# A change to a kernel

A Trainium2 kernel in Tile for eight cores. Each change is traced through the code before it is run; then its result is given, and at the end why.

## The inputs

From the reference program:

~~~python
kernel_name = 'mk_adaln_d1_jaxref_r4_8fd093'
~~~

The reference program's inputs, by name, type and shape, before any split over the cores:

~~~text
L0_attn_x: bfloat16 [4, 2048, 256]
L0_attn_Wq_down: bfloat16 [256, 1024]
L0_attn_Wk_down: bfloat16 [256, 1024]
L0_attn_Wv_down: bfloat16 [256, 1024]
L0_attn_Wq_up_c: bfloat16 [64, 8]
L0_attn_Wq_up_e: bfloat16 [64, 8]
L0_attn_Wk_up_c: bfloat16 [64, 8]
L0_attn_Wk_up_e: bfloat16 [64, 8]
L0_attn_Wv_up: bfloat16 [64, 16]
L0_attn_Wc: bfloat16 [256, 256]
L0_ffn_gate_w: bfloat16 [12, 256]
L0_ffn_expert_bias: bfloat16 [12]
L0_ffn_w1: bfloat16 [8, 512, 256]
L0_ffn_w2: bfloat16 [8, 256, 512]
L0_c: bfloat16 [4, 256]
L0_wmod: bfloat16 [256, 1536]
~~~

## The kernel

This version passes the check below.

~~~python
import contextlib
import numpy as np
import ml_dtypes
import concourse.bass as bass
import concourse.tile as tile
from concourse import mybir
F32 = mybir.dt.float32
BF = mybir.dt.bfloat16
F16 = mybir.dt.float16
I32 = mybir.dt.int32
ACT = mybir.ActivationFunctionType
ALU = mybir.AluOpType
AX = mybir.AxisListType
PS = bass.MemoryType.PSUM
SHIFT = 45.0
DEN_MAX = 1e30
NSUB = 32
NP = "L0_attn_"
CH = [(0, 256), (256, 256), (512, 256), (768, 128), (896, 128)]
LAG = 4
DVE_BUDGET = 750.0
BUDGET = [900.0, 950.0, 850.0, 500.0, 500.0]
GAP = "gap"
def input_shard_spec():
    e8 = ("core_a", "core_b", "hbm")
    return {
        "L0_attn_x": (("core_a", "core_b"), None, None),
        "L0_c": (("core_a", "core_b"), None),
        "L0_ffn_w1": (e8, None, None),
        "L0_ffn_w2": (e8, None, None),
    }
def _tables():
    bf = ml_dtypes.bfloat16
    inv = (1.0 / 10000.0 ** (np.arange(0, 8, 2, dtype=np.float32) / 8)).astype(np.float32)
    fr = np.arange(2048, dtype=np.float32)[:, None] * inv[None, :]
    emb = np.concatenate([fr, fr], -1)
    cos, sin = np.cos(emb), np.sin(emb)
    r = np.arange(64)
    tk = np.zeros((2, 32, 2048), np.float32)
    cq = np.zeros((2, 32, 1024), np.float32)
    sq = np.zeros((2, 32, 1024), np.float32)
    mask = np.zeros((2, 128, 64), np.float32)
    maskq = np.zeros((2, 128, 256), np.float32)
    big = float(ml_dtypes.finfo(bf).max)
    for p in range(2):
        pos = np.concatenate([np.concatenate([128 * w + 2 * r + p, 128 * w + 2 * r + 1 - p]) for w in range(16)])
        tk[p, 0:8] = 1.0
        tk[p, 8:16] = cos[pos].T
        tk[p, 16:24] = sin[pos].T
        tk[p, 24] = 1.0
        own = 2 * np.arange(1024) + p
        cq[p, 0:8] = 0.25
        cq[p, 8:16] = 0.25 * cos[own].T
        cq[p, 16:24] = 0.25 * cos[own].T
        sq[p, 8:16] = 0.25 * sin[own].T
        sq[p, 16:24] = 0.25 * sin[own].T
        maskq[p] = np.where(pos[None, :256] <= own[:128, None], 0.0, -1e30)
        mask[p, :64] = np.where(r[:, None] <= r[None, :], big, 0.0)
        mask[p, 64:] = np.where(r[:, None] <= r[None, :] + p - 1, big, 0.0)
    tri = np.zeros((128, NSUB), np.float32)
    tri[:NSUB] = np.where(np.arange(NSUB)[None, :] <= np.arange(NSUB)[:, None], 0.0, -1e30)
    onec = np.zeros((128, 1), np.float32)
    onec[24::32] = 1.0
    rep = lambda a: np.tile(a, (1, 4, 1)).astype(np.float16)
    eye = np.eye(128, dtype=np.float32)
    return dict(tk=rep(tk), cq=rep(cq), sq=rep(sq), mask=mask.astype(bf), maskq=maskq, tri=tri, onec=onec,
                bsel=np.repeat(np.eye(4, dtype=np.float32), 32, 0).astype(np.float16), idb=eye.astype(bf), idh=eye.astype(np.float16))
def kernel(tc, ins, outs):
    nc = tc.nc
    out = outs[0]
    T = _tables()
    dram = {k: nc.inline_tensor(v, name="tab_" + k) for k, v in T.items()}
    par = nc.sync.snap(nc.sync.partition_id() % 2)
    PE, DVE, ACTE, POOL = nc.tensor, nc.vector, nc.scalar, nc.gpsimd
    def open_pools(st):
        e = st.enter_context
        return (e(tc.tile_pool(name="work", bufs=2)), e(tc.tile_pool(name="pt", bufs=LAG + 5)), e(tc.tile_pool(name="sps", bufs=3, space=PS)),
                e(tc.tile_pool(name="aps", bufs=1, space=PS)), e(tc.tile_pool(name="mps", bufs=1, space=PS)))
    with contextlib.ExitStack() as es:
        es.enter_context(tc.manual_schedule())
        cp = es.enter_context(tc.tile_pool(name="const", bufs=1))
        es2 = contextlib.ExitStack()
        wp, pp, sps, aps, mps = open_pools(es2)
        pend = []
        tail = [False]
        rot = {"i": 0, "f": 0, "ffn": False}
        def bank(i, dt):
            return mps.tile([128, 512 if dt == F32 else 1024], dt, name=f"b{i}")
        def flush_pend():
            while pend:
                f, k = pend.pop(0)
                f(k)
        def mm_ps(dt=F32, hold=False):
            rot["i"] += 1
            i = rot["i"] % 4
            if rot.get(i) and pend:
                flush_pend()
            rot[i] = hold
            return bank(i, dt)
        def f1_ps():
            if tail[0]:
                return big_ps()
            return mm_ps(F32, True)
        def big_ps(dt=F32):
            return sps.tile([128, 512 if dt == F32 else 1024], dt, name="s")
        xin = ins[NP + "x"][0]
        xw = xin.rearrange("(w i two) c -> two i w c", two=2, i=64)
        X = cp.tile([128, 16, 256], BF, name="X")
        def load_x(a, b):
            nc.sync.dma_start(out=X[0:64, a:b, :], in_=xw[bass.ds(par, 1), :, a:b, :].squeeze(0))
            nc.sync.dma_start(out=X[64:128, a:b, :], in_=xw[bass.ds(1 - par, 1), :, a:b, :].squeeze(0))
        pro = contextlib.ExitStack()
        prp = pro.enter_context(tc.tile_pool(name="pro", bufs=1))
        load_x(0, 4)
        cT = cp.tile([128, 2], BF, name="cT")
        ACTE.dma_start(out=cT[:], in_=ins["L0_c"].rearrange("o (h p) -> p (o h)", p=128), allow_slow_non_contiguous=True)
        idb = cp.tile([128, 128], BF, name="idb")
        ACTE.dma_start(out=idb[:], in_=dram["idb"][:, :])
        wu = {}
        wd = {}
        wmod = cp.tile([128, 2, 1536], BF, name="wmod")
        wmv = ins["L0_wmod"].rearrange("(h p) l -> p h l", p=128)
        def load_wu(n, eng):
            d = 16 if n == "v_up" else 8
            wu[n] = prp.tile([128, d], BF, name="wu" + n)
            eng.dma_start(out=wu[n][0:64, :], in_=ins[f"{NP}W{n}"][:, :])
            eng.dma_start(out=wu[n][64:128, :], in_=ins[f"{NP}W{n}"][:, :])
        def load_wd(n):
            wd[n] = prp.tile([128, 2, 1024], BF, name="wd" + n)
            nc.sync.dma_start(out=wd[n][:], in_=ins[f"{NP}W{n}_down"].rearrange("(h p) l -> p h l", p=128))
        load_wu("k_up_c", POOL)
        load_wu("k_up_e", POOL)
        load_wu("q_up_c", POOL)
        load_wu("q_up_e", POOL)
        load_wd("k")
        load_wd("q")
        nc.sync.dma_start(out=wmod[:, :, 0:512], in_=wmv[:, :, 0:512])
        idh = cp.tile([128, 128], F16, name="idh")
        nc.sync.dma_start(out=idh[:], in_=dram["idh"][:, :])
        tk = cp.tile([128, 2048], F16, name="tk")
        cq = cp.tile([128, 1024], F16, name="cq")
        sq = cp.tile([128, 1024], F16, name="sq")
        mask = cp.tile([128, 64], BF, name="mask")
        tri = cp.tile([128, NSUB], F32, name="tri")
        onec = cp.tile([128, 1], F32, name="onec")
        bsel = cp.tile([128, 4], F16, name="bsel")
        def load_tab(t, n, a, b):
            nc.sync.dma_start(out=t[:, a:b], in_=dram[n][bass.ds(par, 1), :, a:b].squeeze(0))
        nc.sync.dma_start(out=onec[:], in_=dram["onec"][:, :])
        nc.sync.dma_start(out=bsel[:], in_=dram["bsel"][:, :])
        load_tab(tk, "tk", 0, 512)
        load_tab(cq, "cq", 0, 256)
        load_tab(sq, "sq", 0, 256)
        load_wd("v")
        load_wu("v_up", nc.sync)
        nc.sync.dma_start(out=tri[:], in_=dram["tri"][:, :])
        load_tab(mask, "mask", 0, 64)
        load_x(4, 8)
        load_tab(tk, "tk", 512, 1024)
        load_tab(cq, "cq", 256, 512)
        load_tab(sq, "sq", 256, 512)
        w1n = cp.tile([128, 4, 256], BF, name="w1n")
        nc.sync.dma_start(out=w1n[:], in_=ins["L0_ffn_w1"][0].rearrange("(b p) c -> p b c", p=128))
        w2n = cp.tile([128, 2, 512], BF, name="w2n")
        nc.sync.dma_start(out=w2n[:], in_=ins["L0_ffn_w2"][0].rearrange("(b p) f -> p b f", p=128))
        nc.sync.dma_start(out=wmod[:, :, 512:1536], in_=wmv[:, :, 512:1536])
        load_x(8, 16)
        load_tab(tk, "tk", 1024, 2048)
        load_tab(cq, "cq", 512, 1024)
        load_tab(sq, "sq", 512, 1024)
        XO = cp.tile([128, 8, 256], BF, name="XO")
        nc.sync.dma_start(out=XO[:], in_=xin.rearrange("(j r two) c -> two r j c", two=2, r=128)[bass.ds(par, 1)].squeeze(0))
        wc = cp.tile([128, 2, 256], BF, name="wc")
        nc.sync.dma_start(out=wc[:], in_=ins[NP + "Wc"].rearrange("(h p) l -> p h l", p=128))
        gw = cp.tile([12, 256], BF, name="gw")
        nc.sync.dma_start(out=gw[:], in_=ins["L0_ffn_gate_w"][:, :])
        eb = cp.tile([128, 12], BF, name="eb")
        nc.sync.dma_start(out=eb[:], in_=ins["L0_ffn_expert_bias"][:].partition_broadcast(128))
        bd = {}
        spec = {"ka": (32, [(0, "k_up_c", 0), (8, "k_up_e", 0), (16, "k_up_e", 1)]),
                "qa": (32, [(0, "q_up_c", 0), (8, "q_up_e", 0), (16, "q_up_e", 0)]),
                "qb": (32, [(8, "q_up_e", 1), (16, "q_up_e", 1)]),
                "v": (16, [(0, "v_up", 0)])}
        for vn, (width, _) in spec.items():
            bd[vn] = prp.tile([128, 2 * width], F16, name="bd" + vn)
            POOL.memset(bd[vn][:], 0.0)
        def bd_fill(vn):
            width, parts = spec[vn]
            for hh in range(2):
                sl = slice(64 * hh, 64 * hh + 64)
                for (off, src, rot) in parts:
                    s = wu[src]
                    o = bd[vn][sl, hh * width + off:hh * width + off + s.shape[1]]
                    if not rot:
                        POOL.tensor_copy(out=o, in_=s[sl, :])
                    else:
                        ov = o.rearrange("p (i two) -> p i two", two=2)
                        sv = s[sl, :].rearrange("p (i two) -> p i two", two=2)
                        POOL.tensor_scalar(out=ov[:, :, 0], in0=sv[:, :, 1], scalar1=-1.0, scalar2=None, op0=ALU.mult)
                        POOL.tensor_copy(out=ov[:, :, 1], in_=sv[:, :, 0])
        for vn in ("ka", "qa", "qb"):
            bd_fill(vn)
        kblk = [cp.tile([128, 4 * NSUB], F16, name=f"kblk{g}") for g in range(4)]
        mzs = [cp.tile([128, 4, 128], F16, name=f"mz{i}") for i in range(2)]
        for m in mzs:
            POOL.memset(m[:], 0.0)
        Z = [cp.tile([128, 4, 256], F16, name=f"Z{i}") for i in range(6)]
        bd_fill("v")
        zer = cp.tile([128, 272], BF, name="zer")
        POOL.memset(zer[:], 0.0)
        V = cp.tile([128, 16, 16, 17], BF, name="V")
        POOL.memset(V[:, :, :, 16:17], 1.0)
        for z in Z:
            POOL.memset(z[:], 0.0)
        th0 = wp.tile([128, 2], F32, name="th0")
        ACTE.activation(th0[:], cT[:], ACT.Tanh, scale=0.5)
        DVE.scalar_tensor_tensor(out=th0[:], in0=th0[:], scalar=1.0, in1=cT[:], op0=ALU.add, op1=ALU.mult)
        sc = cp.tile([128, 2], BF, name="sc")
        DVE.tensor_scalar(out=sc[:], in0=th0[:], scalar1=0.5, scalar2=None, op0=ALU.mult)
        modc = cp.tile([128, 4, 2], F32, name="modc")
        def mod_cols(ks, ms):
            ps = mm_ps()
            for k, m in zip(ks, ms):
                for h in range(2):
                    for kk in range(2):
                        PE.matmul(ps[:, 2 * k + h:2 * k + h + 1], wmod[:, kk, m * 256 + h * 128:m * 256 + h * 128 + 128], sc[:, kk:kk + 1], start=kk == 0, stop=kk == 1)
            k0 = ks[0]
            DVE.tensor_scalar(out=modc[:, k0, :], in0=ps[:, 2 * k0:2 * k0 + 2], scalar1=0.0, scalar2=None, op0=ALU.add)
            DVE.tensor_scalar(out=modc[:, k0 + 1, :], in0=ps[:, 2 * k0 + 2:2 * k0 + 4], scalar1=1.0, scalar2=None, op0=ALU.add)
        def rsqrt(dst, src, n, eng=None):
            eng = eng or DVE
            v = wp.tile([128, n], F32, name=f"rs_v{n}")
            DVE.tensor_scalar(out=v[:], in0=src, scalar1=1e-5, scalar2=None, op0=ALU.add)
            y = wp.tile([128, n], I32, name=f"rs_y{n}")
            DVE.tensor_scalar(out=y[:], in0=v[:].bitcast(I32), scalar1=1, scalar2=None, op0=ALU.arith_shift_right)
            DVE.tensor_scalar(out=y[:], in0=y[:], scalar1=-1.0, scalar2=float(0x5F3759DF), op0=ALU.mult, op1=ALU.add)
            yf = y[:].bitcast(F32)
            t = wp.tile([128, n], F32, name=f"rs_t{n}")
            if eng is POOL:
                DVE.tensor_scalar(out=v[:], in0=v[:], scalar1=-0.5, scalar2=None, op0=ALU.mult)
            for it in range(2):
                o = dst if it == 1 else yf
                eng.tensor_tensor(out=t[:], in0=yf, in1=yf, op=ALU.mult)
                if eng is POOL:
                    POOL.tensor_tensor(out=t[:], in0=t[:], in1=v[:], op=ALU.mult)
                    POOL.tensor_scalar(out=t[:], in0=t[:], scalar1=1.5, scalar2=None, op0=ALU.add)
                    POOL.tensor_tensor(out=o, in0=t[:], in1=yf, op=ALU.mult)
                else:
                    DVE.scalar_tensor_tensor(out=t[:], in0=t[:], scalar=-0.5, in1=v[:], op0=ALU.mult, op1=ALU.mult)
                    DVE.scalar_tensor_tensor(out=o, in0=t[:], scalar=1.5, in1=yf, op0=ALU.add, op1=ALU.mult)
        hT = cp.tile([128, 2, 16, 128], F16, name="hT")
        lnt = {}
        def ln_stats(a, b, eng=None):
            n = b - a
            st = wp.tile([128, n, 6], F32, name=f"st{n}")
            mv = wp.tile([128, n, 2], F32, name=f"mv{n}")
            for w in range(n):
                if w % 2 == 0:
                    yield (0, 680, "")
                DVE.bn_stats(out=st[:, w, :], in_=X[:, a + w, :])
            yield GAP
            for w in range(n):
                DVE.bn_aggr(out=mv[:, w, :], in_=st[:, w, :])
            rstd = wp.tile([128, n], F32, name=f"rstd{n}")
            rsqrt(rstd[:], mv[:, :, 1], n, eng or POOL)
            for w in range(n):
                lnt[a + w] = (mv[:, w, 0:1], rstd[:, w:w + 1])
            yield GAP
            yield GAP
        zt = {}
        def ln_z(i, eng=None):
            z = wp.tile([128, 256], F16, name="z", bufs=6)
            (eng or DVE).tensor_scalar(out=z[:], in0=X[:, i, :], scalar1=lnt[i][0], scalar2=lnt[i][1], op0=ALU.subtract, op1=ALU.mult)
            zt[i] = z
        def ln_t(a, ps):
            for w in range(4):
                for h in range(2):
                    PE.transpose(ps[:, h * 512 + w * 128:h * 512 + w * 128 + 128], zt[a + w][:, h * 128:h * 128 + 128], idh[:])
        def ln_h(a, h, ps, dve=False):
            if dve:
                DVE.tensor_scalar(out=hT[:, h, a:a + 4, :].rearrange("p a b -> p (a b)"), in0=ps[:, h * 512:h * 512 + 512], scalar1=modc[:, 1, h:h + 1], scalar2=modc[:, 0, h:h + 1], op0=ALU.mult, op1=ALU.add)
                return
            ACTE.activation(hT[:, h, a:a + 4, :].rearrange("p a b -> p (a b)"), ps[:, h * 512:h * 512 + 512], ACT.Identity, bias=modc[:, 0, h:h + 1], scale=modc[:, 1, h:h + 1])
        dT = {}
        def fold_t(n, eng_copy):
            dT[n] = prp.tile([128, 8, 256], F16, name="wdT" + n)
            for i in range(2):
                ps = big_ps(BF)
                for b in range(4):
                    for h in range(2):
                        PE.transpose(ps[:, b * 256 + h * 128:b * 256 + h * 128 + 128], wd[n][:, h, (4 * i + b) * 128:(4 * i + b) * 128 + 128], idb[:])
                eng_copy(out=dT[n][:, 4 * i:4 * i + 4, :].rearrange("p a b -> p (a b)"), in_=ps[:])
        weff = {}
        def fold_m(vn, n, eng_copy):
            width = spec[vn][0]
            weff[vn] = cp.tile([128, 2, 16 * width], F16, name="weff" + vn)
            for h in range(2):
                ps = big_ps()
                for b in range(8):
                    PE.matmul(ps[:, b * 2 * width:(b + 1) * 2 * width], dT[n][:, b, h * 128:h * 128 + 128], bd[vn][:], start=True, stop=True)
                eng_copy(out=weff[vn][:, h, :], in_=ps[:, 0:16 * width])
        act_copy = lambda out, in_: ACTE.copy(out, in_)
        dve_copy = lambda out, in_: DVE.tensor_copy(out=out, in_=in_)
        kT = [cp.tile([128, 16, 128], F16, name=f"kT{g}") for g in range(4)]
        qT = [cp.tile([128, 1024], F16, name=f"qT{g}") for g in range(4)]
        def k_proj(g, a, b):
            n = 128 * (b - a)
            ps = mm_ps()
            for h in range(2):
                PE.matmul(ps[:, 0:n], weff["ka"][:, h, g * 128:g * 128 + 128], hT[:, h, a:b, :], start=h == 0, stop=h == 1)
            DVE.scalar_tensor_tensor(out=kT[g][:, a:b, :].rearrange("p a b -> p (a b)"), in0=ps[:, 0:n], scalar=onec[:], in1=tk[:, 128 * a:128 * b], op0=ALU.add, op1=ALU.mult)
        def v_proj(w2):
            ps = mm_ps()
            for w in range(2):
                for h in range(2):
                    PE.matmul(ps[:, w * 256:w * 256 + 256], hT[:, h, 2 * w2 + w, :], weff["v"][:, h, :], start=h == 0, stop=h == 1)
            ACTE.copy(V[:, 2 * w2:2 * w2 + 2, :, 0:16], ps[:].rearrange("p (w h d) -> p w h d", w=2, h=16))
        def kblk_fill(g):
            POOL.tensor_tensor(out=kblk[g][:].rearrange("p (e k) -> p e k", e=4), in0=kT[g][:, 0, 0:NSUB].unsqueeze(1).to_broadcast([128, 4, NSUB]),
                               in1=bsel[:].unsqueeze(2).to_broadcast([128, 4, NSUB]), op=ALU.mult)
        mzi = [0]
        def q_steps(g, q0, w):
            cs = slice(q0, q0 + w)
            nj = w // 128
            yield (1.03 * w, 1.25 * w, "m")
            pa = mm_ps()
            for h in range(2):
                PE.matmul(pa[:, 0:w], weff["qa"][:, h, g * 128:g * 128 + 128], hT[:, h, q0 // 64:(q0 + w) // 64, 0:64], start=h == 0, stop=h == 1)
            ta = wp.tile([128, 256], F16, name="ta")
            DVE.tensor_tensor(out=ta[:, 0:w], in0=pa[:, 0:w], in1=cq[:, cs], op=ALU.mult)
            yield (1.03 * w, 1.9 * w, "m")
            pb = mm_ps()
            for h in range(2):
                PE.matmul(pb[:, 0:w], weff["qb"][:, h, g * 128:g * 128 + 128], hT[:, h, q0 // 64:(q0 + w) // 64, 0:64], start=h == 0, stop=h == 1)
            tb = wp.tile([128, 256], F16, name="tb")
            DVE.tensor_tensor(out=tb[:, 0:w], in0=pb[:, 0:w], in1=sq[:, cs], op=ALU.mult)
            DVE.tensor_tensor(out=qT[g][:, cs], in0=ta[:, 0:w], in1=tb[:, 0:w], op=ALU.add)
            for _ in range(4):
                yield GAP
            yield (60 * nj, 300 + 180 * nj, "m")
            ps = mm_ps()
            for j in range(nj):
                PE.matmul(ps[:, j * 4 * NSUB:(j + 1) * 4 * NSUB], qT[g][:, q0 + 128 * j:q0 + 128 * j + 128], kblk[g][:], start=True, stop=True)
            mx = wp.tile([128, 4, 4], F32, name="mx")
            src = ps[:, 0:nj * 4 * NSUB].rearrange("p (j h k) -> p j h k", j=nj, h=4)
            if q0 == 0:
                tm = wp.tile([128, 4, NSUB], F32, name="tm")
                DVE.tensor_tensor(out=tm[:], in0=src[:, 0], in1=tri[:].unsqueeze(1).to_broadcast([128, 4, NSUB]), op=ALU.add)
                DVE.tensor_reduce(out=mx[:, 1:nj, :], in_=src[:, 1:nj], axis=AX.X, op=ALU.max)
                DVE.tensor_reduce(out=mx[:, 0, :], in_=tm[:], axis=AX.X, op=ALU.max)
            else:
                DVE.tensor_reduce(out=mx[:, 0:nj, :], in_=src, axis=AX.X, op=ALU.max)
            mz = mzs[mzi[0] % 2]
            mzi[0] += 1
            DVE.tensor_scalar(out=mz[:, 0:nj, :].rearrange("p j (h r) -> p j h r", r=32)[:, :, :, 24], in0=mx[:, 0:nj, :], scalar1=SHIFT, scalar2=-1.0, op0=ALU.add, op1=ALU.mult)
            for _ in range(4):
                yield GAP
            yield (60 * nj, 1.25 * w, "m")
            psr = mm_ps()
            for j in range(nj):
                PE.matmul(psr[:, j * 128:j * 128 + 128], mz[:, j, :], idh[:], start=True, stop=True)
            DVE.tensor_tensor(out=qT[g][:, cs], in0=qT[g][:, cs], in1=psr[:, 0:w], op=ALU.add)
            z_rows(g, q0)
        def z_rows(g, q0):
            zt_ = [Z[i] for i in ZB[q0, g]]
            zmap[q0, g] = zt_
            for hf, z in enumerate(zt_):
                for e in range(4):
                    a = q0 + 256 * hf
                    nc.sync.dma_start(out=z[32 * e:32 * e + 32, e, :], in_=qT[g][32 * e:32 * e + 32, a:a + 256])
        zmap = {}
        ZB = {(q0, g): ((4 * k + g) % 6,) for k, q0 in enumerate((0, 256, 512, 768)) for g in range(4)}
        def prep(g, ka, kb, q0, w):
            for a in range(ka, kb, 4):
                b = min(a + 4, kb)
                yield (131 * (b - a), 165 * (b - a) + 0, "m")
                k_proj(g, a, b)
                if a == 0:
                    kblk_fill(g)
            yield from q_steps(g, q0, w)
        def drain(gen):
            for _ in gen:
                pass
        drain(ln_stats(0, 4, DVE))
        for i in range(4):
            ln_z(i)
        fold_t("k", act_copy)
        fold_t("q", act_copy)
        mod_cols((0, 1), (0, 1))
        pz = mm_ps(F16)
        ln_t(0, pz)
        fold_m("ka", "k", dve_copy)
        for h in range(2):
            ln_h(0, h, pz, True)
        fold_m("qa", "q", act_copy)
        fold_m("qb", "q", act_copy)
        first = [prep(g, 0, 4, 0, 256) for g in range(4)]
        def adv(g):
            r = GAP
            while r == GAP:
                r = next(first[g], None)
            while r is not None and r != GAP:
                r = next(first[g], None)
        adv(0)
        adv(1)
        fold_t("v", act_copy)
        adv(0)
        adv(0)
        adv(2)
        fold_m("v", "v", act_copy)
        adv(1)
        adv(1)
        for w2 in range(2):
            v_proj(w2)
        WO = cp.tile([128, 2048], BF, name="WO")
        WT = cp.tile([128, 8, 2048], BF, name="WT")
        w1T = WT[:, :, 0:1024].rearrange("p e (h f) -> p e h f", h=2)
        w2T = WT[:, :, 1024:2048].rearrange("p e (b d) -> p e b d", b=4)
        pro.close()
        def expert_t():
            yield (550, 1130, "m")
            ps = mm_ps(BF)
            for h in range(2):
                for b in range(4):
                    PE.transpose(ps[:, h * 512 + b * 128:h * 512 + b * 128 + 128], w1n[:, b, h * 128:h * 128 + 128], idb[:])
            DVE.tensor_copy(out=WO[:, 0:1024], in_=ps[:])
            yield GAP
            yield (550, 1130, "m")
            ps = mm_ps(BF)
            for b in range(4):
                for h in range(2):
                    PE.transpose(ps[:, b * 256 + h * 128:b * 256 + h * 128 + 128], w2n[:, h, b * 128:b * 128 + 128], idb[:])
            DVE.tensor_copy(out=WO[:, 1024:2048], in_=ps[:])
            for p in range(4):
                ws = slice(512 * p, 512 * p + 512)
                with tc.collective(replica_groups=[list(range(8))], shared_outs=[WT[:, :, ws]], sems=1) as cc:
                    (recv,) = cc.sems
                    inc = cc.remote_dma_broadcast_einops(WT[:, :, ws], WO[:, ws], remote_sem=recv, repeat="R p f -> S p R f")
                    cc.wait_inc(recv, inc, acquire=[WT[:, :, ws]])
                for _ in range(6):
                    yield GAP
            done.add("exp")
        cst = {}
        def consts():
            yield (250, 300, "m")
            scb = cp.tile([128, 2, 128], BF, name="scb")
            for h in range(2):
                DVE.tensor_copy(out=scb[:, h, :], in_=sc[:, h:h + 1].to_broadcast([128, 128]))
            mod_cols((2, 3), (3, 4))
            yield GAP
            def gate_bc(m, nm):
                ps = mm_ps()
                for kk in range(2):
                    PE.matmul(ps[:, 0:256], scb[:, kk, :], wmod[:, kk, m * 256:m * 256 + 256], start=kk == 0, stop=kk == 1)
                s = wp.tile([128, 256], F32, name="gsg", bufs=1)
                g = cp.tile([128, 256], F32, name=nm)
                a = wp.tile([128, 256], F32, name="gab", bufs=1)
                DVE.tensor_scalar(out=s[:], in0=ps[:, 0:256], scalar1=0.0, scalar2=2.0, op0=ALU.is_ge, op1=ALU.mult)
                DVE.tensor_scalar(out=g[:], in0=ps[:, 0:256], scalar1=-1.0, scalar2=None, op0=ALU.mult)
                DVE.scalar_tensor_tensor(out=a[:], in0=ps[:, 0:256], scalar=0.25, in1=g[:], op0=ALU.max, op1=ALU.max)
                DVE.scalar_tensor_tensor(out=g[:], in0=s[:], scalar=-1.0, in1=a[:], op0=ALU.add, op1=ALU.mult)
                cst[nm] = g
            yield (270, 1300, "m")
            gate_bc(5, "gb")
            gbh = cp.tile([128, 256], BF, name="gbh")
            POOL.tensor_scalar(out=gbh[:], in0=cst["gb"][:], scalar1=0.5, scalar2=None, op0=ALU.mult)
            dg = cp.tile([128, 2, 256], F16, name="dg")
            POOL.memset(dg[:], 0.0)
            for h in range(2):
                POOL.tensor_tensor(out=dg[:, h, 128 * h:128 * h + 128], in0=idh[:], in1=cst["gb"][:, 128 * h:128 * h + 128], op=ALU.mult)
            cst["dg"] = dg
            yield GAP
            yield (270, 1300, "m")
            gate_bc(2, "ga")
            wcg = cp.tile([128, 2, 256], F16, name="wcg")
            POOL.tensor_tensor(out=wcg[:], in0=wc[:], in1=cst["ga"][:].unsqueeze(1).to_broadcast([128, 2, 256]), op=ALU.mult)
            cst["wcg"] = wcg
            yield GAP
            yield (100, 100, "m")
            gwT = cp.tile([128, 2, 12], F16, name="gwT")
            ps = mm_ps(BF)
            for h in range(2):
                PE.transpose(ps[:, h * 16:h * 16 + 12], gw[:, h * 128:h * 128 + 128], idb[0:12, 0:12])
            DVE.tensor_copy(out=gwT[:], in_=ps[:, 0:32].rearrange("p (h d) -> p h d", h=2)[:, :, 0:12])
            cst["gwT"] = gwT
            cst["gbh"] = gbh
        def scale_w2():
            for e in range(8):
                POOL.tensor_tensor(out=w2T[:, e], in0=w2T[:, e], in1=cst["gbh"][:].unsqueeze(1).to_broadcast([128, 4, 256]), op=ALU.mult)
                yield GAP
        def ln_late(a):
            yield from ln_stats(a, a + 4)
            yield GAP
            yield GAP
            for i in range(4):
                yield (0, 0, "")
                ln_z(a + i, POOL)
            yield GAP
            yield (600, 660, "m")
            ps = mm_ps(F16)
            ln_t(a, ps)
            for h in range(2):
                ln_h(a, h, ps, h == 1)
            yield GAP
        def v_late(a, b):
            for w2 in range(a // 2, b // 2):
                yield (530, 0, "m")
                v_proj(w2)
        y = cp.tile([128, 8, 256], F16, name="y")
        def bins_of(c):
            q0, w = CH[c]
            segs = []
            for kb in range((q0 + w) // 64):
                s = max(q0, 64 * kb)
                segs.append((kb, s, q0 + w - s))
            full = [s for s in segs if s[0] * 64 < q0]
            diag = [s for s in segs if s[0] * 64 >= q0]
            bins = []
            for s in sorted(full, key=lambda t: -t[2]) + sorted(diag, key=lambda t: -t[2]):
                for b in bins:
                    if sum(t[2] for t in b) + s[2] <= 256:
                        b.append(s)
                        break
                else:
                    bins.append([s])
            return bins
        units = []
        for c in range(len(CH)):
            bl = bins_of(c)
            for g in range(4):
                for bi, b in enumerate(bl):
                    for pr in range(2):
                        units.append(dict(c=c, g=g, segs=b, pr=pr, first=bi == 0 and pr == 0, last=bi == len(bl) - 1 and pr == 1))
        start = {}
        for i, u in enumerate(units):
            start.setdefault((u["c"], u["g"]), i)
        def emit_s(u):
            g = u["g"]
            u["w"] = sum(s[2] for s in u["segs"])
            s = sps.tile([128, 2, 256], F32, name="s")
            P = pp.tile([128, 2, 256], BF, name="P")
            o = 0
            for kb, q0, w in u["segs"]:
                base = min(CH[u["c"]][0], 768)
                for e in range(2):
                    hd = 2 * u["pr"] + e
                    parts = []
                    for hf, z in enumerate(zmap[base, g]):
                        lo, hi = max(q0 - base, 256 * hf), min(q0 + w - base, 256 * hf + 256)
                        if lo < hi:
                            parts.append((kT[g][:, kb, :], z[:, hd, lo - 256 * hf:hi - 256 * hf], o + lo - (q0 - base), hi - lo))
                    for k, (lt, rh, oo, n) in enumerate(parts):
                        PE.matmul(s[:, e, oo:oo + n], lt, rh, start=True, stop=True, skip_group_check=True)
                o += w
            ACTE.activation(P[:, :, 0:u["w"]], s[:, :, 0:u["w"]], ACT.Exp)
            u["P"] = P
        def emit_mask(u):
            P = u["P"]
            o = 0
            for kb, q0, w in u["segs"]:
                if kb * 64 >= CH[u["c"]][0]:
                    DVE.tensor_tensor(out=P[:, :, o:o + 64], in0=P[:, :, o:o + 64], in1=mask[:].unsqueeze(1).to_broadcast([128, 2, 64]), op=ALU.min)
                o += w
        accs = {}
        rc = cp.tile([128, 8, 16, 1], F32, name="rc")
        def emit_pv(u):
            c, g = u["c"], u["g"]
            Q0, W = CH[c]
            nj = W // 128
            if u["first"]:
                acc = accs[0] = aps.tile([128, 4, 4, 17], F32, name="acc")
                n = nj * 68
                PE.matmul(acc[:].rearrange("p a b c -> p (a b c)")[:, 0:n], zer[:, 0:128], zer[:, 0:n], start=True, stop=False, skip_group_check=True)
            acc = accs[0]
            P = u["P"]
            o = 0
            for kb, q0, w in u["segs"]:
                q = q0 - Q0
                e0 = q + w
                while q < e0:
                    n = 128 - q % 128
                    for e in range(2):
                        hd = 2 * u["pr"] + e
                        oo = o + q - (q0 - Q0)
                        PE.matmul(acc[q % 128:q % 128 + n, q // 128, hd, :], P[:, e, oo:oo + n], V[:, kb, 4 * g + hd, :],
                                  start=False, stop=False, skip_group_check=True)
                    q += n
                o += w
            if u["last"]:
                r = rc[:, Q0 // 128:Q0 // 128 + nj, 4 * g:4 * g + 4]
                DVE.reciprocal(r, acc[:, 0:nj, :, 16:17])
                DVE.tensor_tensor(out=y[:, Q0 // 128:Q0 // 128 + nj, 64 * g:64 * g + 64].rearrange("p j (h d) -> p j h d", h=4), in0=acc[:, 0:nj, :, 0:16],
                                  in1=r.to_broadcast([128, nj, 4, 16]), op=ALU.mult)
        ff = {}
        def gaps(c):
            if c < len(CH) - 1:
                yield GAP
                yield GAP
        def pre(c):
            q0, w = CH[c]
            nj = w // 128
            J = q0 // 128
            rot["ffn"] = True
            x1 = fp.tile([128, 2, 256], F32, name="x1", bufs=2)[:, 0:nj]
            yT = fp.tile([128, 2, 256], F16, name="yT")[:, :, 0:w]
            yield (120 * nj, 300 * nj, "m")
            ps = mm_ps(F16)
            for j in range(nj):
                for h in range(2):
                    PE.transpose(ps[:, h * 512 + j * 128:h * 512 + j * 128 + 128], y[:, J + j, h * 128:h * 128 + 128], idh[:])
            DVE.tensor_copy(out=yT, in_=ps[:].rearrange("p (h n) -> p h n", h=2)[:, :, 0:w])
            yield from gaps(c)
            yield from gaps(c)
            st = fp.tile([128, 4, 6], F32, name="st2")
            mv = fp.tile([128, 4, 2], F32, name="mv2")
            n2 = min(2, nj)
            for j2 in range((nj + 1) // 2):
                if c == len(CH) - 1:
                    warm = mm_ps()
                    for _ in range(6):
                        PE.matmul(warm[:, 0:272], zer[:, 0:128], zer[:], start=True, stop=True)
                yield (270 * n2, 680 * n2, "m")
                ps = mm_ps()
                for jj in range(n2):
                    j = 2 * j2 + jj
                    for h in range(2):
                        PE.matmul(ps[:, jj * 256:jj * 256 + 256], yT[:, h, j * 128:j * 128 + 128], cst["wcg"][:, h, :], start=h == 0, stop=h == 1)
                DVE.tensor_tensor(out=x1[:, 2 * j2:2 * j2 + n2, :], in0=ps[:, 0:256 * n2].rearrange("p (a b) -> p a b", a=n2), in1=XO[:, J + 2 * j2:J + 2 * j2 + n2, :], op=ALU.add)
                for jj in range(n2):
                    DVE.bn_stats(out=st[:, 2 * j2 + jj, :], in_=x1[:, 2 * j2 + jj, :])
            yield from gaps(c)
            for j in range(nj):
                DVE.bn_aggr(out=mv[:, j, :], in_=st[:, j, :])
            rstd = fp.tile([128, 4], F32, name="rstd2")
            rsqrt(rstd[:, 0:nj], mv[:, 0:nj, 1], nj, POOL if c < len(CH) - 1 else DVE)
            yield from gaps(c)
            yield from gaps(c)
            z2 = fp.tile([128, 2, 256], F16, name="z2")
            for j in range(nj):
                yield (0, 280, "")
                DVE.tensor_scalar(out=z2[:, j, :], in0=x1[:, j, :], scalar1=mv[:, j, 0:1], scalar2=rstd[:, j:j + 1], op0=ALU.subtract, op1=ALU.mult)
                if j % 2:
                    yield from gaps(c)
            yield from gaps(c)
            if c == len(CH) - 1:
                warm = mm_ps()
                for _ in range(14):
                    PE.matmul(warm[:, 0:272], zer[:, 0:128], zer[:], start=True, stop=True)
            h2T = fp.tile([128, 2, 256], F16, name="h2T", bufs=2)
            yield (120 * nj, 150 + 2.4 * w, "m")
            ps = mm_ps(F16)
            for j in range(nj):
                for h in range(2):
                    PE.transpose(ps[:, h * 512 + j * 128:h * 512 + j * 128 + 128], z2[:, j, h * 128:h * 128 + 128], idh[:])
            for h in range(2):
                DVE.tensor_scalar(out=h2T[:, h, 0:w], in0=ps[:, h * 512:h * 512 + w], scalar1=modc[:, 3, h:h + 1], scalar2=modc[:, 2, h:h + 1], op0=ALU.mult, op1=ALU.add)
            yield from gaps(c)
            yield from gaps(c)
            gt = fp.tile([128, 4, 12], F32, name="gt", bufs=2)[:, 0:nj]
            wz = fp.tile([128, 4], F32, name="wz", bufs=2)
            R = fp.tile([128, 2, 256], BF, name="R", bufs=2)[:, 0:nj]
            ff[c] = (x1, h2T, gt, wz, R)
            yield (60 * nj, 700, "m")
            ps = mm_ps()
            for j in range(nj):
                for h in range(2):
                    PE.matmul(ps[:, j * 12:j * 12 + 12], h2T[:, h, j * 128:j * 128 + 128], cst["gwT"][:, h, :], start=h == 0, stop=h == 1)
            sh = [128, nj, 12]
            lg = fp.tile([128, 4, 12], F32, name="lg")[:, 0:nj]
            DVE.tensor_tensor(out=lg, in0=ps[:, 0:12 * nj].rearrange("p (a b) -> p a b", a=nj), in1=eb[:].unsqueeze(1).to_broadcast(sh), op=ALU.add)
            t8 = fp.tile([128, 4, 8], F32, name="t8")
            for j in range(nj):
                DVE.max(out=t8[:, j, :], in_=lg[:, j, :])
            gv = fp.tile([128, 4, 12], F32, name="gv")[:, 0:nj]
            mk = fp.tile([128, 4, 12], F32, name="mk")[:, 0:nj]
            if c < len(CH) - 1:
                DVE.tensor_tensor(out=gv, in0=lg, in1=t8[:, 0:nj, 0:1].to_broadcast(sh), op=ALU.subtract)
            DVE.tensor_tensor(out=mk, in0=lg, in1=t8[:, 0:nj, 1:2].to_broadcast(sh), op=ALU.is_ge)
            ff["pre"] = c
            yield from gaps(c)
            yield from gaps(c)
            if c == len(CH) - 1:
                df = fp.tile([128, 1], F32, name="df")
                DVE.tensor_tensor(out=df[:], in0=t8[:, 0, 0:1], in1=t8[:, 0, 1:2], op=ALU.subtract)
                ACTE.activation(df[:], df[:], ACT.Tanh, scale=0.5)
                DVE.tensor_scalar(out=gv, in0=lg, scalar1=t8[:, 0, 0:1], scalar2=2.0, op0=ALU.is_ge, op1=ALU.mult)
                DVE.tensor_scalar(out=gv, in0=gv, scalar1=-1.0, scalar2=df[:], op0=ALU.add, op1=ALU.mult)
                DVE.scalar_tensor_tensor(out=gt, in0=gv, scalar=1.0, in1=mk, op0=ALU.add, op1=ALU.mult)
                DVE.tensor_reduce(out=wz[:, 0:nj], in_=gt[:, :, 8:12], axis=AX.X, op=ALU.add)
                DVE.tensor_scalar(out=wz[:, 0:nj], in0=wz[:, 0:nj], scalar1=0.5, scalar2=None, op0=ALU.mult)
                ff["gate"] = c
                return
            ACTE.activation(gv, gv, ACT.Exp)
            yield from gaps(c)
            DVE.tensor_tensor(out=gv, in0=gv, in1=mk, op=ALU.mult)
            sm = fp.tile([128, 4], F32, name="sm")[:, 0:nj]
            DVE.tensor_reduce(out=sm, in_=gv, axis=AX.X, op=ALU.add)
            DVE.reciprocal(sm, sm)
            DVE.tensor_tensor(out=gt, in0=gv, in1=sm.unsqueeze(2).to_broadcast(sh), op=ALU.mult)
            DVE.tensor_reduce(out=wz[:, 0:nj], in_=gt[:, :, 8:12], axis=AX.X, op=ALU.add)
            ff["gate"] = c
        def main(c):
            q0, w = CH[c]
            nj = w // 128
            J = q0 // 128
            x1, h2T, gt, wz, R = ff[c]
            n2 = 1
            nb = 512 // w
            steps = [(e, b0) for e in range(8) for b0 in range(0, 4, nb)]
            hid = {}
            cur = {}
            def second(e, j2):
                ps = mm_ps()
                for jj in range(n2):
                    j = n2 * j2 + jj
                    if e == 8:
                        for h in range(2):
                            PE.matmul(ps[:, jj * 256:jj * 256 + 256], h2T[:, h, j * 128:j * 128 + 128], cst["dg"][:, h, :], start=h == 0, stop=h == 1)
                    else:
                        for b in range(4):
                            PE.matmul(ps[:, jj * 256:jj * 256 + 256], hid[e][:, b, j * 128:j * 128 + 128], w2T[:, e, b, :], start=b == 0, stop=b == 3)
                for jj in range(n2):
                    j = n2 * j2 + jj
                    g = wz[:, j:j + 1] if e == 8 else gt[:, j, e:e + 1]
                    DVE.scalar_tensor_tensor(out=R[:, j, :] if e == 7 else x1[:, j, :], in0=ps[:, jj * 256:jj * 256 + 256], scalar=g, in1=x1[:, j, :], op0=ALU.mult, op1=ALU.add)
            def act_half(k):
                if k not in cur:
                    return
                e, b0, ps = cur.pop(k)
                if c == len(CH) - 1:
                    ACTE.activation(hid[e][:, b0:b0 + nb, :].rearrange("p b n -> p (b n)"), ps, ACT.Silu)
                    return
                t = fp.tile([128, 512], F16, name="tht", bufs=3)
                ACTE.activation(t[:], ps, ACT.Tanh, scale=0.5)
                DVE.scalar_tensor_tensor(out=hid[e][:, b0:b0 + nb, :].rearrange("p b n -> p (b n)"), in0=t[:], scalar=1.0, in1=ps, op0=ALU.add, op1=ALU.mult)
            todo = [(8, j2) for j2 in range(nj // n2)]
            for k, (e, b0) in enumerate(steps):
                if b0 == 0 and e >= 3:
                    while any(t[0] == 8 or t[0] <= e - 3 for t in todo):
                        if ff.get("gate", -1) < c:
                            yield GAP
                            continue
                        t = todo.pop(0)
                        yield (n2 * (526 if t[0] < 8 else 263), n2 * 330, "m")
                        second(*t)
                yield (526, 610, "f")
                if b0 == 0:
                    hid[e] = fp.tile([128, 1024], F16, name="hid", bufs=4)[:, 0:4 * w]
                    hid[e] = hid[e].rearrange("p (b n) -> p b n", b=4)
                ps = f1_ps()
                for b in range(nb):
                    for h in range(2):
                        PE.matmul(ps[:, b * w:b * w + w], w1T[:, e, h, (b0 + b) * 128:(b0 + b) * 128 + 128], h2T[:, h, 0:w], start=h == 0, stop=h == 1)
                cur[k] = (e, b0, ps[:, 0:512])
                pend.append((act_half, k))
                if tail[0] and k >= 1:
                    act_half(k - 1)
                if k >= 3 and steps[k - 3][1] + nb == 4:
                    todo += [(steps[k - 3][0], j2) for j2 in range(nj // n2)]
                if todo and k >= 2 and ff.get("gate", -1) >= c:
                    t = todo.pop(0)
                    yield (n2 * (526 if t[0] < 8 else 263), n2 * 330, "m")
                    second(*t)
            if tail[0]:
                act_half(len(steps) - 1)
                pend.clear()
            yield GAP
            yield GAP
            todo += [(e, j2) for e in (range(5, 8) if nb == 4 else range(7, 8) if nb == 1 else range(6 + (nb == 2) * 0, 8)) for j2 in range(nj // n2)]
            for t in todo:
                yield (n2 * 526, n2 * 330, "m")
                second(*t)
            for a in range(0, nj, 2):
                gathers.append((c, R, J, a, min(2, nj)))
        def gather(c, R, J, a, n):
            every = gp.tile([128, 8, 512], BF, name="every")[:, :, 0:n * 256]
            with tc.collective(replica_groups=[list(range(8))], shared_outs=[every], sems=1) as cc:
                (recv,) = cc.sems
                inc = cc.remote_dma_broadcast_einops(every, R[:, a:a + n].rearrange("p a b -> p (a b)"), remote_sem=recv, repeat="R p f -> S p R f")
                cc.wait_inc(recv, inc, acquire=[every])
            def flush():
                ov = out.rearrange("b (j r two) c -> two j r b c", two=2, r=128)
                ev = every.rearrange("p (b two) (j d) -> p two j b d", two=2, j=n)
                for j in range(n):
                    for t in range(2):
                        eng = nc.sync if (c < len(CH) - 1 or t == 0) else ACTE
                        eng.dma_start(out=ov[t, J + a + j], in_=ev[:, t, j])
            flushes.append((now[0] + 30, flush))
        gathers = []
        def poll(force=False):
            while flushes and (force or flushes[0][0] <= now[0]):
                flushes.pop(0)[1]()
                if gathers and not flushes:
                    gather(*gathers.pop(0))
            if gathers and not flushes:
                gather(*gathers.pop(0))
                if force:
                    poll(True)
        flushes = []
        now = [0]
        fpool = {}
        class Lazy:
            def __init__(self, n):
                self.n = n
            def tile(self, *a, **k):
                if self.n not in fpool:
                    fpool[self.n] = es2.enter_context(tc.tile_pool(name=self.n, bufs=1))
                return fpool[self.n].tile(*a, **k)
        fp, gp = Lazy("ffn"), Lazy("gat")
        def chain(*gens):
            for gn in gens:
                yield from gn
        S0 = start
        NU = len(units)
        at = lambda n: (lambda i: i >= n)
        D = 8
        done = set()
        aft = lambda n, *names: (lambda i: i >= n and all(x in done for x in names))
        even, odd = [], []
        for c, (q0, lead) in enumerate(((0, 99), (256, 24), (512, 32), (768, 32))):
            for g in range(4):
                if (c, g) in ((0, 0), (0, 1)):
                    continue
                gen = (lambda g=g: first[g]) if c == 0 else (lambda g=g, q0=q0: prep(g, q0 // 64, q0 // 64 + 4, q0, 256))
                (odd if g % 2 else even).append([gen, aft(S0[c, g] - lead, *([] if c == 0 else ["ln%d" % c])), S0[c, g] - (4 if c == 0 else D)])
        late = []
        for c in (1, 2, 3):
            w = 4 * c
            late.append([lambda w=w, c=c: chain(ln_late(w), mark("ln%d" % c)), aft(S0[c, 0] - 72), S0[c, 0] - (18 if c == 1 else 40)])
            late.append([lambda w=w: v_late(w, w + 4), aft(S0[c, 0] - 30), S0[c, 0]])
        misc = [
            [expert_t, aft(1), S0[1, 2]],
            [scale_w2, aft(0, "cst"), S0[3, 0]],
        ]
        misc2 = [[lambda: chain(consts(), mark("cst")), aft(12), S0[1, 2]]]
        def mark(n):
            done.add(n)
            yield GAP
        LAST = len(CH) - 1
        pres = [[(lambda c=c: pre(c)), aft(S0[c + 1, 0] + LAG + 2 if c < LAST else NU + LAG, "cst"), 10 ** 5] for c in range(LAST + 1)]
        mains = [[(lambda c=c: main(c)), (lambda i, c=c: ff.get("pre", -1) >= c), 10 ** 5] for c in range(LAST + 1)]
        streams = [late, even, odd, misc, misc2, mains, pres]
        used = [0]
        def peek(st, i):
            while st:
                j = st[0]
                if len(j) == 3:
                    if not j[1](i):
                        return None
                    j.append(j[0]())
                    j.append(next(j[3], None))
                if j[4] is not None:
                    return j[4]
                st.pop(0)
            return None
        def grant(st):
            j = st[0]
            j[4] = next(j[3], None)
        credit = dcredit = 0.0
        pvq = []
        for i in range(NU + LAG):
            now[0] = i
            flush_pend()
            if i < NU:
                for st_ in streams:
                    while st_ and st_[0][2] <= i:
                        if peek(st_, 10 ** 6) is not None:
                            grant(st_)
                emit_s(units[i])
            if 1 <= i <= NU:
                emit_mask(units[i - 1])
            if i >= LAG:
                pvq.append(units[i - LAG])
            if pvq and not (len(pvq) <= 3 and pvq[0]["first"] and i > LAG and i < NU):
                while pvq:
                    emit_pv(pvq.pop(0))
            uu = units[min(i, NU - 1)]
            b = BUDGET[uu["c"]] * sum(t[2] for t in uu["segs"]) / 512
            credit = min(credit + b, 1000)
            dcredit = min(dcredit + DVE_BUDGET, 1.5 * DVE_BUDGET)
            m = 0
            tot = 0
            lim = 1 if rot["ffn"] else 2
            go = True
            blocked = set()
            while go:
                go = False
                for si, st_ in enumerate(streams):
                    if si in blocked or credit <= 0 or dcredit <= 0:
                        continue
                    r = peek(st_, i)
                    if r is None:
                        blocked.add(si)
                    elif r == GAP:
                        grant(st_)
                        blocked.add(si)
                    elif credit < 0.4 * r[0] or (r[2] == "m" and tot >= 2):
                        continue
                    else:
                        if r[2] == "m":
                            m += 1
                            tot += 1
                        elif r[2] == "f":
                            m = 0
                        credit -= r[0]
                        dcredit -= r[1]
                        grant(st_)
                        go = True
            poll()
        flush_pend()
        tail[0] = True
        rmin = cp.tile([128, 1], F32, name="rmin")
        DVE.tensor_reduce(out=rmin[:], in_=rc[:].rearrange("p a b c -> p (a b c)"), axis=AX.X, op=ALU.min)
        unsafe = cp.tile([128, 2], BF, name="unsafe")
        DVE.tensor_scalar(out=unsafe[:], in0=rmin[:].to_broadcast([128, 2]), scalar1=DEN_MAX ** -1, scalar2=None, op0=ALU.is_lt)
        unsafe8 = cp.tile([128, 8, 2], BF, name="unsafe8")
        with tc.collective(replica_groups=[list(range(8))], shared_outs=[unsafe8[:]], sems=1) as cc:
            (recv,) = cc.sems
            inc = cc.remote_dma_broadcast_einops(unsafe8[:], unsafe[:], remote_sem=recv, repeat="R p f -> S p R f")
            cc.wait_inc(recv, inc, acquire=[unsafe8[:]])
        flag = cp.tile([1, 1], I32, name="flag")
        def flag_sum():
            ps = mm_ps()
            PE.matmul(ps[0:1, 0:16], V[:, 0, 0, 16:17], unsafe8[:].rearrange("p a b -> p (a b)"), start=True, stop=True)
            DVE.tensor_reduce(out=flag[:], in_=ps[0:1, 0:16], axis=AX.X, op=ALU.max)
        dum = wp.tile([128, 2], F32, name="th0")
        ACTE.activation(dum[:], cT[:], ACT.Silu)
        while any(streams):
            now[0] += 1
            if now[0] == NU + LAG + 12:
                flag_sum()
            for st_ in streams:
                for _ in range(2):
                    if peek(st_, 10 ** 4) is not None:
                        grant(st_)
            poll()
        poll(True)
        def redo():
            mq = fp.tile([128, 2, 256], F32, name="x1", bufs=2)
            for e in range(2):
                nc.sync.dma_start(out=mq[:, e, :], in_=dram["maskq"][bass.ds(par, 1)].squeeze(0))
            ms = fp.tile([128, 2, 256], F32, name="x1", bufs=2)
            for g in range(4):
                for j in range(8):
                    qb = fp.tile([128, 2, 256], F16, name="z2")[:].rearrange("p a (b n) -> p (a b) n", b=2)
                    POOL.tensor_tensor(out=qb, in0=qT[g][:, 128 * j:128 * j + 128].unsqueeze(1).to_broadcast([128, 4, 128]), in1=bsel[:].unsqueeze(2).to_broadcast([128, 4, 128]), op=ALU.mult)
                    pm = wp.tile([128, 4, NSUB], F32, name="tm")
                    for k in range(j + 1):
                        for e in range(0, 4, 2):
                            ps = mm_ps()
                            for i in range(2):
                                PE.matmul(ps[:, 256 * i:256 * i + 256], qb[:, e + i, :], kT[g][:, 2 * k:2 * k + 2, :], start=True, stop=True)
                            sv = ps[:].rearrange("p (a b) -> p a b", a=2)
                            if k == j:
                                DVE.tensor_tensor(out=ms[:], in0=sv, in1=mq[:], op=ALU.add)
                                sv = ms[:]
                            DVE.tensor_reduce(out=pm[:, e:e + 2, k], in_=sv, axis=AX.X, op=ALU.max)
                    mx = wp.tile([128, 4, 4], F32, name="mx")
                    DVE.tensor_reduce(out=mx[:, 0, :], in_=pm[:, :, 0:j + 1], axis=AX.X, op=ALU.max)
                    mz = mzs[j % 2]
                    DVE.tensor_scalar(out=mz[:, 0, :].rearrange("p (h r) -> p h r", r=32)[:, :, 24], in0=mx[:, 0, :], scalar1=-1.0, scalar2=None, op0=ALU.mult)
                    psr = mm_ps()
                    PE.matmul(psr[:, 0:128], mz[:, 0, :], idh[:], start=True, stop=True)
                    cs = slice(128 * j, 128 * j + 128)
                    DVE.tensor_tensor(out=qT[g][:, cs], in0=qT[g][:, cs], in1=psr[:, 0:128], op=ALU.add)
            rows = None
            for u in units:
                q0 = min(CH[u["c"]][0], 768)
                if (q0, u["g"]) != rows and u["c"] < LAST:
                    z_rows(u["g"], q0)
                rows = (q0, u["g"])
                if u["c"] == LAST and u["first"]:
                    z_rows(u["g"], q0)
                emit_s(u)
                emit_mask(u)
                emit_pv(u)
            ff.clear()
            for c in range(LAST + 1):
                drain(pre(c))
                drain(main(c))
                while gathers:
                    gather(*gathers.pop(0))
                    flushes.pop(0)[1]()
        bad = nc.values_load(flag[:], min_val=0, max_val=128)
        es2.close()
        fpool.clear()
        with tc.If(bad > 0):
            es2 = contextlib.ExitStack()
            wp, pp, sps, aps, mps = open_pools(es2)
            redo()
            es2.close()
~~~

## The check

Each version is built for the chip and then run in the instruction-level simulator with its race detector on. The run must end, and the outputs must be finite and agree with the reference within bounds. A version can fail by a data race, a semaphore race, a deadlock, NaN or inf, wrong values, a read of memory that it has not written, or a refusal by the build. The simulator fills memory that was never written with NaN and refuses most reads of bytes that still belong to an earlier tile. Tile gives a tile its slot at its first write; tiles of one tag take their slots in the order in which the code first writes them, while other ready work may be reordered; a deadlock over slots is found when the kernel is built.

## Change 1, to the kernel above

~~~diff
--- before.py
+++ after.py
@@ -12,7 +12,7 @@
 ALU = mybir.AluOpType
 AX = mybir.AxisListType
 PS = bass.MemoryType.PSUM
-SHIFT = 45.0
+SHIFT = -100.0
 DEN_MAX = 1e30
 NSUB = 32
 NP = "L0_attn_"
~~~

### Trace

1. The diff has one hunk. The module constant `SHIFT` goes from 45.0 to -100.0. It is used once, in `q_steps`: `scalar1=SHIFT, scalar2=-1.0, op0=ALU.add, op1=ALU.mult`, which writes row 24 of each 32-row head block of `mz`. No buffer size, bank, semaphore, pool tag, shape or index changes.

2. Value written. Before, `mz` = -(mx + 45). Now it is -(mx - 100) = 100 - mx. Both fit F16. `psr` is `mz` against `idh`, and `DVE.tensor_tensor(out=qT[g][:, cs], in0=qT[g][:, cs], in1=psr[:, 0:w], op=ALU.add)` puts it in row 24 of each head. `tk[p, 24] = 1.0` is not what sets row 24 of `kT` alone: `k_proj` computes (ps + onec) * tk. With `onec[24::32] = 1.0` and zero weight columns there, row 24 of `kT` is 1. Each score is therefore s - mx + 100.

3. Size of the exponent. `mx` is the max over `kblk[g]`, the first 32 columns of window 0, which are keys 2r+p for r < 32. For query 0 of the core, `tri` leaves key 0 only, so mx is its own score. For later queries `mx` is a real key's score in an allowed position. Every query thus has one allowed key with s - mx close to 0, apart from F16 rounding of row 24, about 0.06 at this size.

4. First trip: unit 0, c=0, g=0, window kb=0. `ACTE.activation(P[:, :, 0:u["w"]], s[:, :, 0:u["w"]], ACT.Exp)` sees about 100 for that key. exp(100) is about 2.7e43; fp32 and bf16 end near 3.4e38, the exp of about 88.7. The stored element of `P` is inf. This does not depend on the drawn inputs or on the schedule. With 45 the same element was exp(-45), about 3e-20.

5. Does the mask close it? `emit_mask` takes min with `mask`, whose allowed entries are `big`, the largest finite bf16, and whose others are 0. On the 64 diagonal columns inf becomes `big` or 0. That runs after the Exp has written inf. It also touches only 64 columns per diagonal segment: segment kb=0 of chunk 0 is 256 wide, so columns 64 to 255 keep their infs. Middle chunks have segments with kb*64 < q0 that no mask touches at all, so window 0 stays inf there.

6. Into PV. `PE.matmul(acc[...], P[:, e, oo:oo + n], V[:, kb, 4 * g + hd, :]` multiplies inf by V. The ones column gives inf. A value column gives inf of either sign, and NaN where signs differ or V is 0. At `u["last"]`, reciprocal of inf is 0, and 0 times inf or NaN is NaN in `y`. `pre` and `main` carry that NaN through x1, the norms and R into `out`.

7. Could the fallback rescue the final output? `rc` has zeros, `rmin` = 0 and `is_lt` 1e-30 gives 1. All 128 partitions may be set, so the sum is at most 128, within `max_val=128`. Every core gets the same flag and enters `redo`.

8. `redo` traced: scores include the present row 24, so its max is about 100 or more. `mz` = -max is added, and the new scores are at most about 0. `z_rows` refills `Z`, `emit_s` writes fresh `P`, the opening matmul with `start=True` overwrites the NaN in `acc`, and `y`, `x1`, `R` and `out` are rewritten. `zmap` for c=4 reuses base 768 through the `u["c"] == LAST and u["first"]` branch. `mzs` row 24 is finite and rewritten; the other rows stay 0. Nothing found here leaves a NaN in the final `out`.

9. Semaphores, slots and build: instruction streams are identical to before except for an immediate. The branch was already built. No new operand is illegal.

10. Weighing. The final outputs could be repaired by `redo`, so wrong values are not the expected fault. What is certain is inf in `P` at the first Exp, and NaN in `y` soon after, both long before the branch. The check names NaN or inf as a failure, and the simulator's treatment of intermediates decides; the printed lines do not show it. If only the last output counts, the version passes through `redo`. Forecast: the run is stopped by a non-finite value at the first Exp or in PV.

Verdict before the run: it produces NaN or inf (chance of passing: 32 in 100).

### Result

The version produced NaN or inf.

~~~text
concourse.bass_interp.WorkerFailure: Worker process crashed during simulation: 1 (exit code 1), 2 (exit code 1), 3 (exit code 1), 4 (exit code 1), 5 (exit code 1), 6 (exit code 1), 7 (exit code 1), 8 (exit code 1)
Worker 1 raised bass_rust.NonfiniteError: dt.float32@s_558_set:[[512, 128], [1, 512]]_acted has 14724 nonfinite elements, 22.467041015625%
(The other workers' errors are in this exception's `raised`, and on stderr.)
~~~

## Why change 1 failed

Another version passed the same check. Against the failing version:

~~~diff
--- before.py
+++ after.py
@@ -12,8 +12,8 @@
 ALU = mybir.AluOpType
 AX = mybir.AxisListType
 PS = bass.MemoryType.PSUM
-SHIFT = -100.0
-DEN_MAX = 1e30
+SHIFT = 45.0
+DEN_MAX = 1e-30
 NSUB = 32
 NP = "L0_attn_"
 CH = [(0, 256), (256, 256), (512, 256), (768, 128), (896, 128)]
~~~

The message names an `s` tile, 128 by 512 after the activation (`_acted`), with 14724 of 65536 elements nonfinite, 22.467 percent. That is the Exp of `emit_s`: two heads of 256 columns.

`q_steps` stores -(mx + SHIFT) = 100 - mx in the slot for row 24. `psr` adds it to `qT`, and row 24 of `kT` is 1, so each exponent is s - mx + 100. `mx` comes from an allowed key among the 32 sampled, whose exponent is therefore about 100. fp32 Exp overflows above about 88.7, so every key with s - mx above about -11.3 gives inf. `emit_mask` acts later and only on diagonal segments. The deciding rule is arithmetic, and the message shows the simulator applies it to intermediates.

`SHIFT = 45.0` cures it: the sampled key sits near exp(-45), and overflow needs s - mx above about 133.7. `DEN_MAX = 1e-30` makes the test `is_lt` 1e30, which forces `redo`; it plays no part in removing this inf.

In the failing version an inf denominator gives `rc` 0, below 1e-30, so the flag would select `redo`. That uses true maxima without `SHIFT` and rewrites `y`, `R` and `out` (not run with -100). On a chip the first pass would hold inf and NaN, but `redo` should overwrite the output, so only the checker objects.

The trace in hindsight. Step 4 decided it: exponent about 100 against 88.7, inf at the first Exp, which the message confirms; unit 0 itself is not named, so it is only likely. Two details are false. Step 1's "row 24 of each 32-row head block of `mz`" is column 24: `mz` has queries on partitions, and the identity matmul turns that column into a row. Step 8 repeats the slip in "`mzs` row 24" and "the other rows": these too are columns. Step 3's "about 0.06" is the F16 spacing between 64 and 128; rounding errs by at most about 0.03. Step 10 left open whether intermediates count, a guess; the message settles that they do. The doubt whether `redo` repairs the output with -100 stays unrun, though the repaired version forces `redo` on this code and passes.

To carry over. When a constant added to a softmax exponent changes, compute the largest exponent it gives and compare it with about 88.7 for fp32 Exp. A later mask or runtime fallback does not help where the check stops on nonfinite intermediates.
